# A change to a kernel

A Trainium2 kernel in Tile. Each change is traced through the code before it is run; then its result is given, and at the end why.

## The kernel

This version passes the check below.

~~~python
from contextlib import ExitStack
import concourse.bass as bass
import concourse.tile as tile
from concourse import mybir
from concourse.masks import make_identity
from concourse._compat import with_exitstack
F32 = mybir.dt.float32
U8 = mybir.dt.uint8
I32 = mybir.dt.int32
AF = mybir.ActivationFunctionType
ALU = mybir.AluOpType
AX = mybir.AxisListType
P = 128
LN_EPS = 1e-5
L2_EPS = 1e-12
SCALE = 8.0
MASKED = 1e30
BIG = 3e38
@with_exitstack
def kernel_body(ctx: ExitStack, tc: tile.TileContext, a: dict, out: bass.AP):
    nc = tc.nc
    x, lat = a["x"], a["ctx_1024"]
    B, S, D = x.shape
    M = lat.shape[1]
    wq, wkv, wo = a["L0_xattn_Wq"], a["L0_xattn_Wkv"], a["L0_xattn_Wo"]
    INNER = wq.shape[1]
    DH = 64
    H = INNER // DH
    NC = D // P
    NI = INNER // P
    NT = S // P
    NK = NT + 1
    KEYS = S + M
    E = a["L0_ffn_router_w"].shape[1]
    RH = a["L0_ffn_routed_w1"].shape[2]
    NS, _, SH = a["L0_ffn_shared_w1"].shape
    NRC = RH // P
    NTT = B * NT
    TB = 512
    NTB = B * S // TB
    TPB = TB // P
    NL = 2 * NTT + E - 1
    const = ctx.enter_context(tc.tile_pool(name="const", bufs=1))
    keep = ctx.enter_context(tc.tile_pool(name="keep", bufs=1))
    at = ExitStack()
    ac = at.enter_context(tc.tile_pool(name="ac", bufs=1))
    xs = []
    cs = []
    for b in range(B):
        xt = keep.tile([P, NT, D], F32, name=f"x{b}")
        for g in range(NT // 4):
            nc.sync.dma_start(
                out=xt[:, 4 * g : 4 * g + 4, :],
                in_=x[b, 4 * g * P : (4 * g + 4) * P, :].rearrange("(t p) d -> p t d", p=P),
            )
        xs.append(xt)
        ct = ac.tile([M, D], F32, name=f"c{b}")
        nc.scalar.dma_start(out=ct, in_=lat[b])
        cs.append(ct)
    wkv_sb = ac.tile([P, NC, 2 * INNER], F32, name="wkv_sb")
    nc.scalar.dma_start(out=wkv_sb, in_=wkv.rearrange("(c p) f -> p c f", p=P))
    wq_sb = ac.tile([P, NC, INNER], F32, name="wq_sb")
    nc.scalar.dma_start(out=wq_sb, in_=wq.rearrange("(c p) f -> p c f", p=P))
    wo_sb = ac.tile([P, NI, D], F32, name="wo_sb")
    nc.scalar.dma_start(out=wo_sb, in_=wo.rearrange("(c p) f -> p c f", p=P))
    rw_sb = const.tile([P, NC, E], F32, name="rw_sb")
    nc.scalar.dma_start(out=rw_sb, in_=a["L0_ffn_router_w"].rearrange("(c p) f -> p c f", p=P))
    def column(name):
        t = ac.tile([P, NC], F32, name=f"col_{name}")
        with nc.allow_non_contiguous_dma(reason="a short vector, one element per partition"):
            nc.gpsimd.dma_start(out=t, in_=a[name].rearrange("(c p) -> p c", p=P))
        return t
    def head_column(name):
        t = ac.tile([P, 1], F32, name=f"col_{name}")
        for r in range(P // DH):
            nc.gpsimd.dma_start(
                out=t[r * DH : (r + 1) * DH, :], in_=a[name].rearrange("(d o) -> d o", o=1)
            )
        return t
    def row(pool, name, n):
        t = pool.tile([P, n], F32, name=f"row_{name}")
        nc.gpsimd.dma_start(out=t, in_=a[name].partition_broadcast(P))
        return t
    lxw, lxb = column("L0_xattn_ln_x_w"), column("L0_xattn_ln_x_b")
    llw, llb = column("L0_xattn_ln_l_w"), column("L0_xattn_ln_l_b")
    qs, ks = head_column("L0_xattn_q_scale"), head_column("L0_xattn_k_scale")
    low, lob = row(ac, "L0_xattn_ln_o_w", D), row(ac, "L0_xattn_ln_o_b", D)
    ebias = row(const, "L0_ffn_expert_bias", E)
    ident = const.tile([P, P], F32, name="ident")
    make_identity(nc, ident)
    neghalf = const.tile([P, NT], F32, name="neghalf")
    nc.gpsimd.memset(neghalf, -0.5)
    revidx_i = const.tile([P, E], I32, name="revidx_i")
    nc.gpsimd.iota(revidx_i, pattern=[[-1, E]], base=E, channel_multiplier=0)
    revidx = const.tile([P, E], F32, name="revidx")
    nc.vector.tensor_copy(revidx, revidx_i)
    ones = const.tile([P, P], F32, name="ones")
    nc.gpsimd.memset(ones, 1.0)
    tri = const.tile([P, P], F32, name="tri")
    nc.gpsimd.affine_select(
        out=tri, in_=ones, pattern=[[1, P]], compare_op=ALU.is_gt, fill=0.0, base=0, channel_multiplier=-1
    )
    tileno_i = const.tile([P, NL], I32, name="tileno_i")
    nc.gpsimd.iota(tileno_i, pattern=[[1, NL]], base=0, channel_multiplier=0)
    tileno = const.tile([P, NL], F32, name="tileno")
    nc.vector.tensor_copy(tileno, tileno_i)
    upto = const.tile([P, NL], F32, name="upto")
    nc.vector.tensor_scalar(out=upto, in0=tileno, scalar1=float(P), scalar2=None, op0=ALU.mult)
    mbias = []
    for b in range(B):
        m32 = ac.tile([P, M // 4], I32, name=f"m32_{b}")
        nc.gpsimd.dma_start(out=m32, in_=a["mask"][b].partition_broadcast(P))
        mb = ac.tile([P, M + KEYS], F32, name=f"mbias{b}")
        nc.gpsimd.memset(mb[:, M:KEYS], 0.0)
        for o in (0, KEYS):
            nc.vector.tensor_scalar(
                out=mb[:, o : o + M], in0=m32.bitcast(U8), scalar1=1.0, scalar2=MASKED,
                op0=ALU.subtract, op1=ALU.mult,
            )
        mbias.append(mb)
    dram = ctx.enter_context(tc.tile_pool(name="dram", bufs=1, space=bass.MemoryType.DRAM))
    sorted_x = dram.tile([(NL + 1) * P, D], F32, name="sorted_x")
    sorted_y = dram.tile([NL * P, D], F32, name="sorted_y")
    for i in range(0, (NL + 1) * P, 4 * P):
        nc.sync.dma_start(
            out=sorted_x[i : i + 4 * P, :].rearrange("(p r) d -> p (r d)", p=P), in_=mbias[0][:, M:KEYS]
        )
    h2T = [keep.tile([P, NC, TB], F32, name=f"h2T{i}") for i in range(NTB)]
    h2 = dram.tile([NTT * P, D], F32, name="h2")
    def power(pool, o, v, tag, op, const_):
        n = o.shape[1]
        t = pool.tile([P, NT], F32, tag=tag, name=tag)[: o.shape[0], :n]
        nc.vector.tensor_scalar(out=t, in0=v, scalar1=const_, scalar2=None, op0=op)
        nc.gpsimd.tensor_tensor(out=o, in0=t, in1=neghalf[: o.shape[0], :n], op=ALU.pow)
    with at:
        kvp = at.enter_context(tc.tile_pool(name="kvp", bufs=1))
        big = at.enter_context(tc.tile_pool(name="big", bufs=4))
        prob = at.enter_context(tc.tile_pool(name="prob", bufs=4))
        wk = at.enter_context(tc.tile_pool(name="wk", bufs=2))
        sm = at.enter_context(tc.tile_pool(name="sm", bufs=4))
        ps_tp = at.enter_context(tc.tile_pool(name="ps_tp", bufs=2, space=bass.MemoryType.PSUM))
        ps_po = at.enter_context(tc.tile_pool(name="ps_po", bufs=1, space=bass.MemoryType.PSUM))
        NB = 5
        SCW = NB * TB
        MID = 2 * TB
        def stats(v, mv):
            st = sm.tile([P, nc.vector.BN_STATS_DIM], F32, tag="st", name="st")[: v.shape[0], :]
            nc.vector.bn_stats(out=st, in_=v)
            nc.vector.bn_aggr(out=mv, in_=st)
        kc = kvp.tile([P, NI, 2, M], F32, name="kc")
        nc.gpsimd.memset(kc, 0.0)
        def transposes_of(n):
            return ps_tp.tile([P, 4, P], F32, tag="tp", name=n)
        def normalized(b):
            xt, ct = xs[b], cs[b]
            xhT = big.tile([P, NC, KEYS], F32, tag="big", name="xhT")
            mv = sm.tile([P, NT, 2], F32, name="mv", bufs=2)
            for t in range(NT):
                stats(xt[:, t, :], mv[:, t, :])
            r1 = sm.tile([P, NT], F32, name="r1", bufs=2)
            power(sm, r1, mv[:, :, 1], "ve", ALU.add, LN_EPS)
            v2 = sm.tile([P, NT], F32, name="v2", bufs=2)
            nc.vector.tensor_tensor(out=v2, in0=mv[:, :, 1], in1=r1, op=ALU.mult)
            nc.vector.tensor_tensor(out=v2, in0=v2, in1=r1, op=ALU.mult)
            r2 = sm.tile([P, NT], F32, name="r2", bufs=2)
            power(sm, r2, v2, "ve", ALU.add, LN_EPS)
            nc.vector.tensor_tensor(out=r2, in0=r2, in1=r1, op=ALU.mult)
            for g in range(NT // 4):
                pst = [transposes_of(f"pst{c}") for c in range(NC)]
                for i in range(4):
                    t = 4 * g + i
                    xn = wk.tile([P, D], F32, tag="hn", name="xn", bufs=3)
                    nc.vector.tensor_scalar(
                        out=xn, in0=xt[:, t, :], scalar1=mv[:, t, 0:1], scalar2=r2[:, t : t + 1],
                        op0=ALU.subtract, op1=ALU.mult,
                    )
                    for c in range(NC):
                        nc.tensor.transpose(pst[c][:, i, :], xn[:, c * P : (c + 1) * P], ident)
                for c in range(NC):
                    nc.scalar.activation(
                        xhT[:, c, g * 4 * P : (g + 1) * 4 * P], pst[c].rearrange("p t k -> p (t k)"),
                        AF.Identity, bias=llb[:, c : c + 1], scale=llw[:, c : c + 1],
                    )
            mvc = sm.tile([P, 2], F32, name="mvc")[:M, :]
            stats(ct, mvc)
            rc = sm.tile([P, 1], F32, name="rc")[:M, :]
            power(sm, rc, mvc[:, 1:2], "ve", ALU.add, LN_EPS)
            cn = wk.tile([P, D], F32, tag="hn", name="cn", bufs=3)[:M, :]
            nc.vector.tensor_scalar(
                out=cn, in0=ct, scalar1=mvc[:, 0:1], scalar2=rc, op0=ALU.subtract, op1=ALU.mult
            )
            psc = transposes_of("psc")[:, :NC, :M]
            for c in range(NC):
                nc.tensor.transpose(psc[:, c, :], cn[:, c * P : (c + 1) * P], ident[:M, :M])
            for c in range(NC):
                nc.scalar.activation(
                    xhT[:, c, S:KEYS], psc[:, c, :], AF.Identity,
                    bias=lxb[:, c : c + 1], scale=lxw[:, c : c + 1],
                )
            return xhT
        def project(pp, xhT, cols, w, w0):
            for c in range(NC):
                nc.tensor.matmul(
                    pp, xhT[:, c, cols], w[:, c, w0 : w0 + INNER], start=(c == 0), stop=(c == NC - 1)
                )
        def l2_normed(pp):
            n = pp.shape[0]
            sq = wk.tile([P, INNER], F32, tag="sq", name="sq", bufs=1)[:n, :]
            nc.scalar.activation(sq, pp, AF.Square)
            ss = sm.tile([P, H], F32, name="ss")[:n, :]
            nc.vector.tensor_reduce(
                out=ss, in_=sq.rearrange("p (h d) -> p h d", d=DH), axis=AX.X, op=ALU.add
            )
            rn = sm.tile([P, H], F32, name="rn")[:n, :]
            power(sm, rn, ss, "se", ALU.max, L2_EPS * L2_EPS)
            nn = wk.tile([P, INNER], F32, tag="nn", name="nn", bufs=3)[:n, :]
            nc.vector.tensor_tensor(
                out=nn.rearrange("p (h d) -> p h d", d=DH),
                in0=pp.rearrange("p (h d) -> p h d", d=DH),
                in1=rn.unsqueeze(2).to_broadcast([n, H, DH]),
                op=ALU.mult,
            )
            return nn
        def transposed(nn):
            n = nn.shape[0]
            pt = transposes_of("pt")[:, :, :n]
            for c in range(NI):
                nc.tensor.transpose(pt[:, c, :], nn[:, c * P : (c + 1) * P], ident[:n, :n])
            return pt
        def projections(xhT, ps_pp):
            kT = kvp.tile([P, NI, S], F32, name="kT")
            qT = kvp.tile([P, NI, S], F32, name="qT")
            v = kvp.tile([P, NK, INNER], F32, name="v")
            def bank(n):
                return ps_pp.tile([P, INNER], F32, tag="pp", name="pp")[:n, :]
            late = []
            def finish():
                while late:
                    which, t, nn = late.pop(0)
                    pt = transposed(nn)
                    if t == NT:
                        for r in range(2):
                            rows = slice(r * DH, (r + 1) * DH)
                            nc.vector.tensor_scalar(
                                out=kc[rows, :, r, :], in0=pt[rows, :, :], scalar1=ks[rows, :],
                                scalar2=None, op0=ALU.mult,
                            )
                    elif which == "k":
                        nc.vector.tensor_scalar(
                            out=kT[:, :, t * P : (t + 1) * P], in0=pt, scalar1=ks, scalar2=None, op0=ALU.mult
                        )
                    else:
                        nc.scalar.activation(
                            qT[:, :, t * P : (t + 1) * P], pt, AF.Identity, bias=0.0, scale=qs
                        )
            for t in range(NK):
                cols = slice(t * P, min((t + 1) * P, KEYS))
                n = cols.stop - cols.start
                new = []
                pk = bank(n)
                project(pk, xhT, cols, wkv_sb, 0)
                new.append(("k", t, l2_normed(pk)))
                if t < NT:
                    pq = bank(n)
                    project(pq, xhT, cols, wq_sb, 0)
                    new.append(("q", t, l2_normed(pq)))
                pv = bank(n)
                project(pv, xhT, cols, wkv_sb, INNER)
                nc.scalar.copy(v[:n, t, :], pv)
                finish()
                late.extend(new)
            finish()
            return kT, qT, v
        TG = 2
        GW = TG * P
        NG = NT // TG
        def attended(b, g, oT):
            y_ps = ps_po.tile([P, TB], F32, tag="po", name="y_ps")
            for i in range(TG):
                for c in range(NI):
                    nc.tensor.matmul(
                        y_ps[:, i * D : (i + 1) * D], oT[:, c, i * P : (i + 1) * P], wo_sb[:, c, :],
                        start=(c == 0), stop=(c == NI - 1),
                    )
            y = wk.tile([P, TG, D], F32, tag="y", name="y", bufs=1)
            nc.scalar.copy(y.rearrange("p t d -> p (t d)"), y_ps)
            hns = []
            for i in range(TG):
                t = g * TG + i
                xt = xs[b][:, t, :]
                mv = sm.tile([P, 2], F32, name="mvo")
                stats(y[:, i, :], mv)
                r = sm.tile([P, 1], F32, name="ro")
                power(sm, r, mv[:, 1:2], "ve", ALU.add, LN_EPS)
                yn = wk.tile([P, D], F32, tag="yn", name="yn", bufs=1)
                nc.vector.tensor_scalar(
                    out=yn, in0=y[:, i, :], scalar1=mv[:, 0:1], scalar2=r, op0=ALU.subtract, op1=ALU.mult
                )
                nc.gpsimd.tensor_tensor(out=yn, in0=yn, in1=low, op=ALU.mult)
                nc.gpsimd.tensor_tensor(out=yn, in0=yn, in1=lob, op=ALU.add)
                nc.gpsimd.tensor_tensor(out=xt, in0=xt, in1=yn, op=ALU.add)
                mv2 = sm.tile([P, 2], F32, name="mv2")
                stats(xt, mv2)
                r2 = sm.tile([P, 1], F32, name="r2b")
                power(sm, r2, mv2[:, 1:2], "ve", ALU.add, LN_EPS)
                hn = wk.tile([P, D], F32, tag="hn", name="hn", bufs=3)
                nc.vector.tensor_scalar(
                    out=hn, in0=xt, scalar1=mv2[:, 0:1], scalar2=r2, op0=ALU.subtract, op1=ALU.mult
                )
                nc.sync.dma_start(out=h2[(b * NT + t) * P : (b * NT + t + 1) * P, :], in_=hn)
                hns.append((t, hn))
            def late():
                ph = transposes_of("ph")
                for i, (t, hn) in enumerate(hns):
                    for c in range(NC):
                        nc.tensor.transpose(ph[:, 2 * c + i, :], hn[:, c * P : (c + 1) * P], ident)
                t0 = (b * NT + g * TG) % TPB
                nc.scalar.copy(
                    h2T[(b * NT + g * TG) // TPB][:, :, t0 * P : t0 * P + GW],
                    ph.rearrange("p (c t) k -> p c (t k)", c=NC),
                )
            return late
        def attention(b, kT, qT, v, ps_sc, after):
            steps = [(g, j, i) for g in range(NG) for j in range(NI) for i in range(TG)]
            state = {}
            def scores(u, half):
                g, j, i = steps[u]
                t = g * TG + i
                q = qT[:, j, t * P : (t + 1) * P]
                if half == 0:
                    state["sc", u] = ps_sc.tile([P, SCW], F32, tag="sc", name="sc")
                sc = state["sc", u]
                for r in range(2):
                    rows = slice(r * DH, (r + 1) * DH)
                    o = half * TB + (0 if r == 0 else MID + TB)
                    nc.tensor.matmul(
                        sc[:, o : o + TB], q[rows, :], kT[rows, j, half * TB : (half + 1) * TB],
                        start=True, stop=True,
                    )
                if half == 0:
                    return
                mid = sc[:, MID : MID + TB].rearrange("p (a k) -> p a k", k=M)
                nc.tensor.matmul(mid[:, 0 :: TB // M - 1, :], q, kc[:, j, :, :], start=True, stop=True)
                if i == 0:
                    state["sums", g, j] = sm.tile([P, TG, 2], F32, name="sums")
                for r in range(2):
                    o = 0 if r == 0 else SCW - KEYS
                    p = prob.tile([P, KEYS], F32, tag="p", name="p")
                    nm = sm.tile([P, 1], F32, name="nm")
                    nc.vector.tensor_tensor_reduce(
                        out=p, in0=sc[:, o : o + KEYS], in1=mbias[b][:, M - r * M : M - r * M + KEYS],
                        scale=-SCALE, scalar=BIG, op0=ALU.add, op1=ALU.min, accum_out=nm,
                    )
                    nc.scalar.activation(
                        p, p, AF.Exp, bias=nm, scale=-1.0, accum_out=state["sums", g, j][:, i, r : r + 1]
                    )
                    state["p", u, r] = p
                del state["sc", u]
            def transpose_probs(u, k):
                g, j, i = steps[u]
                cols = slice(i * P, (i + 1) * P)
                if k == 0 and i == 0:
                    for r in range(2):
                        state["pT", g, j, r] = big.tile([P, NK, GW], F32, tag="big", name="pT")
                tp = transposes_of("tp")
                if k < 4:
                    r, c0 = k // 2, 4 * (k % 2)
                    p = state["p", u, r][:, r * M : r * M + S]
                    for c in range(4):
                        nc.tensor.transpose(tp[:, c, :], p[:, (c0 + c) * P : (c0 + c + 1) * P], ident)
                    dst = state["pT", g, j, r][:, c0 : c0 + 4, cols]
                    if k % 2 == 0:
                        nc.scalar.copy(dst, tp)
                    else:
                        nc.vector.tensor_copy(dst, tp)
                else:
                    for r in range(2):
                        p = state.pop(("p", u, r))
                        o = S if r == 0 else 0
                        nc.tensor.transpose(tp[:M, r, :], p[:, o : o + M], ident)
                    for r in range(2):
                        nc.scalar.copy(state["pT", g, j, r][:M, NT, cols], tp[:M, r, :])
            def weighted(g, j, c):
                n = P if c < NT else M
                if c == 0:
                    ri = sm.tile([P, TG, 2], F32, name="ri")
                    nc.vector.reciprocal(ri, state.pop(("sums", g, j)))
                    rw = wk.tile([P, TG, P], F32, tag="rw", name="rw", bufs=1)
                    nc.gpsimd.tensor_copy(
                        rw.rearrange("p t (r d) -> p (t r) d", d=DH),
                        ri.rearrange("p t r -> p (t r)").unsqueeze(2).to_broadcast([P, TG * 2, DH]),
                    )
                    rt = transposes_of("rt")
                    for i in range(TG):
                        nc.tensor.transpose(rt[:, i, :], rw[:, i, :], ident)
                    rb = wk.tile([P, GW], F32, tag="rb", name="rb", bufs=1)
                    nc.scalar.copy(rb, rt[:, :TG, :].rearrange("p t k -> p (t k)"))
                    state["rb"] = rb
                    state["po"] = ps_po.tile([P, TB], F32, tag="po", name="po")[:, :GW]
                po = state["po"]
                for r in range(2):
                    h = 2 * j + r
                    nc.tensor.matmul(
                        po[r * DH : (r + 1) * DH, :], v[:n, c, h * DH : (h + 1) * DH],
                        state["pT", g, j, r][:n, c, :], start=(c == 0), stop=(c == NK - 1),
                    )
                if c == NK - 1:
                    if j == 0:
                        state["oT"] = wk.tile([P, NI, GW], F32, tag="oT", name="oT")
                    nc.vector.tensor_tensor(
                        out=state["oT"][:, j, :], in0=po, in1=state.pop("rb"), op=ALU.mult
                    )
                    for r in range(2):
                        del state["pT", g, j, r]
            jobs = list(after)
            n = len(steps)
            scores(0, 0)
            scores(0, 1)
            for u in range(n + TG):
                if u < n:
                    transpose_probs(u, 0)
                    transpose_probs(u, 1)
                if u + 1 < n:
                    scores(u + 1, 0)
                if u < n:
                    transpose_probs(u, 2)
                    transpose_probs(u, 3)
                if u + 1 < n:
                    scores(u + 1, 1)
                if u < n:
                    transpose_probs(u, 4)
                if jobs:
                    more = jobs.pop(0)()
                    if more:
                        jobs.append(more)
                w = u // TG - 1
                if w >= 0:
                    g, j = divmod(w, NI)
                    half = (NK + 1) // 2
                    for c in range(0, half) if u % TG == 0 else range(half, NK):
                        weighted(g, j, c)
                    if u % TG == TG - 1 and j == NI - 1:
                        oT = state.pop("oT")
                        jobs.append(lambda g=g, oT=oT: attended(b, g, oT))
            return jobs
        left = []
        for b in range(B):
            with tc.manual_schedule(engines={mybir.EngineType.PE}):
                with tc.tile_pool(name="ps_pp", bufs=NB, space=bass.MemoryType.PSUM) as ps_pp:
                    kT, qT, v = projections(normalized(b), ps_pp)
                with tc.tile_pool(name="ps_sc", bufs=1, space=bass.MemoryType.PSUM) as ps_sc:
                    left = attention(b, kT, qT, v, ps_sc, left)
                while b == B - 1 and left:
                    more = left.pop(0)()
                    if more:
                        left.append(more)
    with ExitStack() as ff:
        wr = ff.enter_context(tc.tile_pool(name="wr", bufs=1))
        hp = ff.enter_context(tc.tile_pool(name="hp", bufs=1))
        rp = ff.enter_context(tc.tile_pool(name="rp", bufs=1))
        xp = ff.enter_context(tc.tile_pool(name="xp", bufs=3))
        yp = ff.enter_context(tc.tile_pool(name="yp", bufs=3))
        ps_h = ff.enter_context(tc.tile_pool(name="ps_h", bufs=2, space=bass.MemoryType.PSUM))
        ps_o = ff.enter_context(tc.tile_pool(name="ps_o", bufs=2, space=bass.MemoryType.PSUM))
        ps_t = ff.enter_context(tc.tile_pool(name="ps_t", bufs=2, space=bass.MemoryType.PSUM))
        sw12 = wr.tile([P, NC, 2, SH], F32, name="sw12")
        sw3 = wr.tile([P, SH // P, D], F32, name="sw3")
        for i, n in enumerate(("w1", "w2")):
            for c in range(NC):
                nc.sync.dma_start(out=sw12[:, c, i, :], in_=a[f"L0_ffn_shared_{n}"][0, c * P : (c + 1) * P, :])
        nc.sync.dma_start(out=sw3, in_=a["L0_ffn_shared_w3"][0].rearrange("(c p) f -> p c f", p=P))
        rw12 = wr.tile([P, NC, E, 2, RH], F32, name="rw12")
        rw3 = wr.tile([P, NRC, E, D], F32, name="rw3")
        for e0 in range(0, E, E // 2):
            es = slice(e0, e0 + E // 2)
            for c in range(NC):
                rows = slice(c * P, (c + 1) * P)
                for i, n in enumerate(("w1", "w2")):
                    nc.sync.dma_start(
                        out=rw12[:, c, es, i, :], in_=a[f"L0_ffn_routed_{n}"][es, rows, :].rearrange("e p f -> p e f")
                    )
                nc.sync.dma_start(
                    out=rw3[:, c, es, :], in_=a["L0_ffn_routed_w3"][es, rows, :].rearrange("e p f -> p e f")
                )
        every = [P, NTT, E]
        landed = mybir.DependencyInfo(mybir.DependencyClass.Sync, mybir.DependencyReason.DATA)
        def small(shape, name, dtype=F32, tag=""):
            return rp.tile(shape, dtype, name=name, tag=tag or name)
        def choose():
            pr = ps_h.tile([P, NTT, E], F32, tag="ph0", name="pr")
            for g in range(NTT):
                cols = slice((g % TPB) * P, (g % TPB + 1) * P)
                for c in range(NC):
                    nc.tensor.matmul(
                        pr[:, g, :], h2T[g // TPB][:, c, cols], rw_sb[:, c, :],
                        start=(c == 0), stop=(c == NC - 1),
                    )
            score = small(every, "score")
            nc.vector.tensor_scalar(
                out=score, in0=pr, scalar1=-1.0, scalar2=87.0, op0=ALU.mult, op1=ALU.min
            )
            nc.scalar.activation(score, score, AF.Exp)
            nc.vector.tensor_scalar(out=score, in0=score, scalar1=1.0, scalar2=None, op0=ALU.add)
            nc.vector.reciprocal(score, score)
            sel = small(every, "sel", tag="t0")
            nc.vector.tensor_tensor(
                out=sel, in0=score, in1=ebias.unsqueeze(1).to_broadcast(every), op=ALU.add
            )
            best = small([P, NTT], "best")
            hot = [small(every, f"hot{k}") for k in range(2)]
            for k in range(2):
                nc.vector.tensor_reduce(out=best, in_=sel, axis=AX.X, op=ALU.max)
                nc.vector.tensor_tensor(
                    out=hot[k], in0=sel, in1=best.unsqueeze(2).to_broadcast(every), op=ALU.is_equal
                )
                nc.vector.tensor_tensor(
                    out=hot[k], in0=hot[k], in1=revidx.unsqueeze(1).to_broadcast(every), op=ALU.mult
                )
                nc.vector.tensor_reduce(out=best, in_=hot[k], axis=AX.X, op=ALU.max)
                nc.vector.tensor_tensor(
                    out=hot[k], in0=hot[k], in1=best.unsqueeze(2).to_broadcast(every), op=ALU.is_equal
                )
                if k == 0:
                    nc.vector.scalar_tensor_tensor(
                        out=sel, in0=hot[0], scalar=-BIG, in1=sel, op0=ALU.mult, op1=ALU.add
                    )
            both = small(every, "both", tag="t1")
            nc.vector.tensor_tensor(out=both, in0=hot[0], in1=hot[1], op=ALU.add)
            return score, hot, both
        def place(score, hot, both):
            flat = both.rearrange("p g e -> p (g e)")
            before = ps_h.tile(every, F32, tag="ph1", name="before")
            nc.tensor.matmul(before.rearrange("p g e -> p (g e)"), tri, flat, start=True, stop=True)
            total = ps_h.tile(every, F32, tag="ph0", name="total")
            nc.tensor.matmul(total.rearrange("p g e -> p (g e)"), ones, flat, start=True, stop=True)
            cum = [small(every, f"cum{i}") for i in range(2)]
            nc.vector.tensor_copy(cum[0], total)
            src, step = 0, 1
            while step < NTT:
                dst = 1 - src
                nc.vector.tensor_copy(cum[dst][:, :step, :], cum[src][:, :step, :])
                nc.vector.tensor_tensor(
                    out=cum[dst][:, step:, :], in0=cum[src][:, step:, :], in1=cum[src][:, : NTT - step, :],
                    op=ALU.add,
                )
                src, step = dst, 2 * step
            cum = cum[src]
            more = small([P, E, NTT], "more", tag="t1")
            nc.vector.tensor_tensor(
                out=more, in0=cum[:, NTT - 1, :].unsqueeze(2).to_broadcast([P, E, NTT]),
                in1=upto[:, :NTT].unsqueeze(1).to_broadcast([P, E, NTT]), op=ALU.is_gt,
            )
            ends = [small([P, E], f"ends{i}") for i in range(2)]
            tiles = small([P, E], "tiles")
            nc.vector.tensor_reduce(out=tiles, in_=more, axis=AX.X, op=ALU.add)
            nc.vector.tensor_copy(ends[0], tiles)
            src, step = 0, 1
            while step < E:
                dst = 1 - src
                nc.vector.tensor_copy(ends[dst][:, :step], ends[src][:, :step])
                nc.vector.tensor_tensor(
                    out=ends[dst][:, step:], in0=ends[src][:, step:], in1=ends[src][:, : E - step], op=ALU.add
                )
                src, step = dst, 2 * step
            ends = ends[src]
            past = small([1, NL, E], "past")
            nc.vector.tensor_tensor(
                out=past, in0=ends[:1, :].unsqueeze(1).to_broadcast([1, NL, E]),
                in1=tileno[:1, :].unsqueeze(2).to_broadcast([1, NL, E]), op=ALU.is_le,
            )
            expert = small([1, NL], "expert")
            nc.vector.tensor_reduce(out=expert, in_=past, axis=AX.X, op=ALU.add)
            nc.vector.tensor_scalar(
                out=expert, in0=expert, scalar1=float(E - 1), scalar2=None, op0=ALU.min
            )
            expert_i = small([1, NL], "expert_i", I32)
            nc.vector.tensor_copy(expert_i, expert)
            first = small([P, E], "first")
            nc.vector.tensor_tensor(out=first, in0=ends, in1=tiles, op=ALU.subtract)
            nc.vector.tensor_scalar(out=first, in0=first, scalar1=float(P), scalar2=None, op0=ALU.mult)
            row_ = small(every, "row_")
            nc.vector.tensor_tensor(out=row_, in0=cum, in1=before, op=ALU.add)
            nc.vector.tensor_tensor(out=row_, in0=row_, in1=total, op=ALU.subtract)
            nc.vector.tensor_tensor(
                out=row_, in0=row_, in1=first.unsqueeze(1).to_broadcast(every), op=ALU.add
            )
            rows, gate = [], []
            for k in range(2):
                picked = small(every, "picked", tag="t1")
                nc.vector.tensor_tensor(out=picked, in0=hot[k], in1=row_, op=ALU.mult)
                r = small([P, NTT], f"rows{k}")
                nc.vector.tensor_reduce(out=r, in_=picked, axis=AX.X, op=ALU.add)
                ri = small([P, NTT], f"rows_i{k}", I32)
                nc.vector.tensor_copy(ri, r)
                rows.append(ri)
            for k in range(2):
                nc.vector.tensor_tensor(out=hot[k], in0=hot[k], in1=score, op=ALU.mult)
                gt = small([P, NTT], f"gate{k}")
                nc.vector.tensor_reduce(out=gt, in_=hot[k], axis=AX.X, op=ALU.add)
                gate.append(gt)
            return expert_i, rows, gate
        def shared_hidden(tb):
            gT = hp.tile([P, SH // P, TB], F32, name="gT")
            for f in range(SH // P):
                ph = []
                for i in range(2):
                    pi = ps_h.tile([P, TB], F32, tag=f"ph{i}", name=f"ph{i}")
                    for c in range(NC):
                        nc.tensor.matmul(
                            pi, sw12[:, c, i, f * P : (f + 1) * P], h2T[tb][:, c, :],
                            start=(c == 0), stop=(c == NC - 1),
                        )
                    ph.append(pi)
                sl = yp.tile([P, TB], F32, name="sl", bufs=2)
                nc.scalar.activation(sl, ph[0], AF.Silu)
                nc.vector.tensor_tensor(out=gT[:, f, :], in0=ph[1], in1=sl, op=ALU.mult)
            return gT
        def shared_out(tb, gT):
            for i in range(TPB):
                g = tb * TPB + i
                po = ps_o.tile([P, D], F32, tag="po", name="po2")
                for f in range(SH // P):
                    nc.tensor.matmul(
                        po, gT[:, f, i * P : (i + 1) * P], sw3[:, f, :],
                        start=(f == 0), stop=(f == SH // P - 1),
                    )
                xt = xs[g // NT][:, g % NT, :]
                nc.vector.tensor_tensor(out=xt, in0=po, in1=xt, op=ALU.add)
        def scatter(rows):
            made = []
            for g in range(NTT):
                hg = yp.tile([P, D], F32, tag="yg", name="hg")
                nc.scalar.dma_start(out=hg, in_=h2[g * P : (g + 1) * P, :])
                for k in range(2):
                    ins = nc.gpsimd.indirect_dma_start(
                        out=sorted_x[:, :], out_offset=bass.IndirectOffsetOnAxis(ap=rows[k][:, g : g + 1], axis=0),
                        in_=hg, in_offset=None,
                    ).ins
                    for other in made:
                        tc.declare_no_dep(ins, other, reason="rows of different tokens or choices")
                    made.append(ins)
            return made
        def routed(expert_i, scattered):
            xT, hid, gTs, es = {}, {}, {}, {}
            def enter(j):
                xr = xp.tile([P, D], F32, name="xr")
                ins = nc.sync.dma_start(out=xr, in_=sorted_x[j * P : (j + 1) * P, :]).ins
                for other in scattered:
                    tc.add_manual_dep(ins, other.name, landed, reason="any of them may write its rows")
                pt = ps_t.tile([P, NC, P], F32, tag="pt", name="ptx")
                for c in range(NC):
                    nc.tensor.transpose(pt[:, c, :], xr[:, c * P : (c + 1) * P], ident)
                xT[j] = xp.tile([P, NC, P], F32, name="xT")
                nc.scalar.copy(xT[j], pt)
            def first(j):
                if j % 8 == 0:
                    n = min(8, NL - j)
                    _, vals = nc.values_load_multi_w_load_instructions(
                        expert_i[:1, j : j + n], engines=[mybir.EngineType.PE], min_val=0, max_val=E - 1,
                        skip_runtime_bounds_check_because="a count of at most E ends, cut at E - 1",
                    )
                    for i in range(n):
                        es[j + i] = vals[i]
                ph = ps_h.tile([P, 2, RH], F32, tag=f"ph{j % 2}", name="phr")
                w = rw12.rearrange("p c e i f -> p c (e i f)")
                for c in range(NC):
                    nc.tensor.matmul(
                        ph.rearrange("p i f -> p (i f)"), xT[j][:, c, :],
                        w[:, c, bass.ds(es[j] * (2 * RH), 2 * RH)],
                        start=(c == 0), stop=(c == NC - 1),
                    )
                sl = xp.tile([P, RH], F32, name="slr")
                nc.scalar.activation(sl, ph[:, 0, :], AF.Silu)
                hid[j] = xp.tile([P, RH], F32, name="hid")
                nc.vector.tensor_tensor(out=hid[j], in0=ph[:, 1, :], in1=sl, op=ALU.mult)
            def turn(j):
                pt = ps_t.tile([P, NRC, P], F32, tag="pt", name="ptg")
                for f in range(NRC):
                    nc.tensor.transpose(pt[:, f, :], hid[j][:, f * P : (f + 1) * P], ident)
                gTs[j] = xp.tile([P, NRC, P], F32, name="gTr")
                nc.vector.tensor_copy(gTs[j], pt)
            def second(j):
                po = ps_o.tile([P, D], F32, tag="po", name="por")
                w = rw3.rearrange("p c e d -> p c (e d)")
                for f in range(NRC):
                    nc.tensor.matmul(
                        po, gTs[j][:, f, :], w[:, f, bass.ds(es[j] * D, D)],
                        start=(f == 0), stop=(f == NRC - 1),
                    )
                y = yp.tile([P, D], F32, name="y")
                nc.scalar.copy(y, po)
                nc.sync.dma_start(out=sorted_y[j * P : (j + 1) * P, :], in_=y)
            for j in range(-2, NL + 1):
                if 0 <= j + 2 < NL:
                    enter(j + 2)
                if 0 <= j + 1 < NL:
                    first(j + 1)
                if 0 <= j < NL:
                    turn(j)
                if 0 <= j - 1 < NL:
                    second(j - 1)
        def gather(rows, gate, g):
            xt = xs[g // NT][:, g % NT, :]
            for k in range(2):
                y = yp.tile([P, D], F32, name="yg")
                nc.gpsimd.indirect_dma_start(
                    out=y, out_offset=None, in_=sorted_y[:, :],
                    in_offset=bass.IndirectOffsetOnAxis(ap=rows[k][:, g : g + 1], axis=0),
                )
                nc.vector.scalar_tensor_tensor(
                    out=xt, in0=y, scalar=gate[k][:, g : g + 1], in1=xt, op0=ALU.mult, op1=ALU.add
                )
        def store(g):
            nc.sync.dma_start(
                out=out[g // NT, (g % NT) * P : (g % NT + 1) * P, :], in_=xs[g // NT][:, g % NT, :]
            )
        with tc.manual_schedule(engines={mybir.EngineType.PE}):
            marks = choose()
            gT = shared_hidden(0)
            expert_i, rows, gate = place(*marks)
            scattered = scatter(rows)
            shared_out(0, gT)
            for tb in range(1, NTB // 2):
                shared_out(tb, shared_hidden(tb))
            routed(expert_i, scattered)
            for g in range(NTT):
                gather(rows, gate, g)
            for g in range(NTT // 2):
                store(g)
            for tb in range(NTB // 2, NTB):
                shared_out(tb, shared_hidden(tb))
                for i in range(TPB):
                    store(tb * TPB + i)
_INS = [
    "x", "ctx_1024", "mask_BxS2_bk0",
    "L0_xattn_ln_x_w", "L0_xattn_ln_x_b", "L0_xattn_ln_l_w", "L0_xattn_ln_l_b",
    "L0_xattn_Wq", "L0_xattn_Wkv", "L0_xattn_q_scale", "L0_xattn_k_scale", "L0_xattn_Wo",
    "L0_xattn_ln_o_w", "L0_xattn_ln_o_b",
    "L0_ffn_router_w", "L0_ffn_expert_bias",
    "L0_ffn_shared_w1", "L0_ffn_shared_w2", "L0_ffn_shared_w3",
    "L0_ffn_routed_w1", "L0_ffn_routed_w2", "L0_ffn_routed_w3",
]
def kernel(**inputs):
    import numpy as _np
    import concourse.bacc as _bacc
    import concourse.tile as _tile
    from concourse import mybir as _mybir
    from concourse.bass_utils import run_bass_kernel_spmd as _run
    nc = _bacc.Bacc("TRN2", target_bir_lowering=False, num_devices=1)
    arrays, args = {}, {}
    for name in _INS:
        v = _np.ascontiguousarray(inputs[name])
        if v.dtype == _np.bool_:
            v = v.view(_np.int32)
        arrays[f"in_{name}_dram"] = v
        args[name] = nc.dram_tensor(
            f"in_{name}_dram", v.shape, _mybir.dt.from_np(v.dtype), kind="ExternalInput"
        ).ap()
    args["mask"] = args.pop("mask_BxS2_bk0")
    out = nc.dram_tensor("out_0_dram", arrays["in_x_dram"].shape, F32, kind="ExternalOutput").ap()
    with _tile.TileContext(nc) as tc:
        kernel_body(tc, args, out)
    r = _run(nc, [arrays], core_ids=[0])
    return r.results[0]["out_0_dram"]
~~~

## The check

Each version is built for the chip and then run in the instruction-level simulator with its race detector on. The run must end, and the outputs must be finite and agree with the reference within bounds. A version can fail by a data race, a semaphore race, a deadlock, NaN or inf, wrong values, a read of memory that it has not written, or a refusal by the build. The simulator fills memory that was never written with NaN and refuses most reads of bytes that still belong to an earlier tile. Tile gives a tile its slot at its first write; tiles of one tag take their slots in the order in which the code first writes them, while other ready work may be reordered; a deadlock over slots is found when the kernel is built.

## Change 1, to the kernel above

~~~diff
--- before.py
+++ after.py
@@ -134,8 +134,9 @@
         nc.gpsimd.tensor_tensor(out=o, in0=t, in1=neghalf[: o.shape[0], :n], op=ALU.pow)
     with at:
         kvp = at.enter_context(tc.tile_pool(name="kvp", bufs=1))
-        big = at.enter_context(tc.tile_pool(name="big", bufs=4))
-        prob = at.enter_context(tc.tile_pool(name="prob", bufs=4))
+        xp_ = at.enter_context(tc.tile_pool(name="xp_", bufs=1))
+        big = at.enter_context(tc.tile_pool(name="big", bufs=2))
+        prob = at.enter_context(tc.tile_pool(name="prob", bufs=2))
         wk = at.enter_context(tc.tile_pool(name="wk", bufs=2))
         sm = at.enter_context(tc.tile_pool(name="sm", bufs=4))
         ps_tp = at.enter_context(tc.tile_pool(name="ps_tp", bufs=2, space=bass.MemoryType.PSUM))
@@ -149,11 +150,13 @@
             nc.vector.bn_aggr(out=mv, in_=st)
         kc = kvp.tile([P, NI, 2, M], F32, name="kc")
         nc.gpsimd.memset(kc, 0.0)
+        vc = kvp.tile([P, NI, 2, DH], F32, name="vc")
+        nc.gpsimd.memset(vc, 0.0)
         def transposes_of(n):
             return ps_tp.tile([P, 4, P], F32, tag="tp", name=n)
         def normalized(b):
             xt, ct = xs[b], cs[b]
-            xhT = big.tile([P, NC, KEYS], F32, tag="big", name="xhT")
+            xhT = xp_.tile([P, NC, KEYS + M], F32, name="xhT")
             mv = sm.tile([P, NT, 2], F32, name="mv", bufs=2)
             for t in range(NT):
                 stats(xt[:, t, :], mv[:, t, :])
@@ -193,10 +196,11 @@
             for c in range(NC):
                 nc.tensor.transpose(psc[:, c, :], cn[:, c * P : (c + 1) * P], ident[:M, :M])
             for c in range(NC):
-                nc.scalar.activation(
-                    xhT[:, c, S:KEYS], psc[:, c, :], AF.Identity,
-                    bias=lxb[:, c : c + 1], scale=lxw[:, c : c + 1],
-                )
+                for o in (S, KEYS):
+                    nc.scalar.activation(
+                        xhT[:, c, o : o + M], psc[:, c, :], AF.Identity,
+                        bias=lxb[:, c : c + 1], scale=lxw[:, c : c + 1],
+                    )
             return xhT
         def project(pp, xhT, cols, w, w0):
             for c in range(NC):
@@ -230,7 +234,7 @@
         def projections(xhT, ps_pp):
             kT = kvp.tile([P, NI, S], F32, name="kT")
             qT = kvp.tile([P, NI, S], F32, name="qT")
-            v = kvp.tile([P, NK, INNER], F32, name="v")
+            v = kvp.tile([P, NT, INNER], F32, name="v")
             def bank(n):
                 return ps_pp.tile([P, INNER], F32, tag="pp", name="pp")[:n, :]
             late = []
@@ -264,9 +268,16 @@
                     pq = bank(n)
                     project(pq, xhT, cols, wq_sb, 0)
                     new.append(("q", t, l2_normed(pq)))
-                pv = bank(n)
-                project(pv, xhT, cols, wkv_sb, INNER)
-                nc.scalar.copy(v[:n, t, :], pv)
+                pv = bank(P)
+                project(pv, xhT, slice(t * P, (t + 1) * P), wkv_sb, INNER)
+                if t < NT:
+                    nc.scalar.copy(v[:, t, :], pv)
+                else:
+                    for r in range(2):
+                        rows = slice(r * DH, (r + 1) * DH)
+                        nc.scalar.copy(
+                            vc[rows, :, r, :], pv[rows, :].rearrange("p (j r d) -> p j r d", r=2, d=DH)[:, :, r, :]
+                        )
                 finish()
                 late.extend(new)
             finish()
@@ -341,77 +352,84 @@
                     return
                 mid = sc[:, MID : MID + TB].rearrange("p (a k) -> p a k", k=M)
                 nc.tensor.matmul(mid[:, 0 :: TB // M - 1, :], q, kc[:, j, :, :], start=True, stop=True)
-                if i == 0:
-                    state["sums", g, j] = sm.tile([P, TG, 2], F32, name="sums")
+                if i == 0 and j == 0:
+                    state["sums", g] = sm.tile([P, TG, NI, 2], F32, name="sums", bufs=3)
+                both = prob.tile([P, 2 * KEYS], F32, tag="p", name="p")
+                state["p", u] = both
                 for r in range(2):
                     o = 0 if r == 0 else SCW - KEYS
-                    p = prob.tile([P, KEYS], F32, tag="p", name="p")
+                    p = both[:, r * KEYS : (r + 1) * KEYS]
                     nm = sm.tile([P, 1], F32, name="nm")
                     nc.vector.tensor_tensor_reduce(
                         out=p, in0=sc[:, o : o + KEYS], in1=mbias[b][:, M - r * M : M - r * M + KEYS],
                         scale=-SCALE, scalar=BIG, op0=ALU.add, op1=ALU.min, accum_out=nm,
                     )
                     nc.scalar.activation(
-                        p, p, AF.Exp, bias=nm, scale=-1.0, accum_out=state["sums", g, j][:, i, r : r + 1]
-                    )
-                    state["p", u, r] = p
+                        p, p, AF.Exp, bias=nm, scale=-1.0, accum_out=state["sums", g][:, i, j, r : r + 1]
+                    )
                 del state["sc", u]
-            def transpose_probs(u, k):
+            def transpose_probs(u, r):
                 g, j, i = steps[u]
+                both = state["p", u]
+                if r == 0 and i == 0:
+                    state["pT", g, j] = big.tile([P, 2 * NT + 1, GW], F32, tag="big", name="pT")
+                pT = state["pT", g, j]
                 cols = slice(i * P, (i + 1) * P)
-                if k == 0 and i == 0:
-                    for r in range(2):
-                        state["pT", g, j, r] = big.tile([P, NK, GW], F32, tag="big", name="pT")
-                tp = transposes_of("tp")
-                if k < 4:
-                    r, c0 = k // 2, 4 * (k % 2)
-                    p = state["p", u, r][:, r * M : r * M + S]
+                p = both[:, r * (KEYS + M) : r * (KEYS + M) + S]
+                for k in range(2):
+                    tp = transposes_of("tp")
                     for c in range(4):
-                        nc.tensor.transpose(tp[:, c, :], p[:, (c0 + c) * P : (c0 + c + 1) * P], ident)
-                    dst = state["pT", g, j, r][:, c0 : c0 + 4, cols]
-                    if k % 2 == 0:
+                        nc.tensor.transpose(tp[:, c, :], p[:, (4 * k + c) * P : (4 * k + c + 1) * P], ident)
+                    dst = pT[:, r * NT + 4 * k : r * NT + 4 * k + 4, cols]
+                    if k == 0:
                         nc.scalar.copy(dst, tp)
                     else:
                         nc.vector.tensor_copy(dst, tp)
+            def transpose_context(u):
+                g, j, i = steps[u]
+                tp = transposes_of("tp")
+                nc.tensor.transpose(tp[:, 0, :], state.pop(("p", u))[:, S : S + 2 * M], ident)
+                nc.scalar.copy(state["pT", g, j][:, 2 * NT, i * P : (i + 1) * P], tp[:, 0, :])
+            def weighted(g, j, c):
+                if c == 0:
+                    state["po"] = ps_po.tile([P, TB], F32, tag="po", name="po")[:, :GW]
+                po = state["po"]
+                pT = state["pT", g, j]
+                if c == NT:
+                    nc.tensor.matmul(
+                        po, vc[:, j, :, :].rearrange("p r d -> p (r d)"), pT[:, 2 * NT, :], start=False, stop=True
+                    )
                 else:
                     for r in range(2):
-                        p = state.pop(("p", u, r))
-                        o = S if r == 0 else 0
-                        nc.tensor.transpose(tp[:M, r, :], p[:, o : o + M], ident)
-                    for r in range(2):
-                        nc.scalar.copy(state["pT", g, j, r][:M, NT, cols], tp[:M, r, :])
-            def weighted(g, j, c):
-                n = P if c < NT else M
-                if c == 0:
-                    ri = sm.tile([P, TG, 2], F32, name="ri")
-                    nc.vector.reciprocal(ri, state.pop(("sums", g, j)))
-                    rw = wk.tile([P, TG, P], F32, tag="rw", name="rw", bufs=1)
-                    nc.gpsimd.tensor_copy(
-                        rw.rearrange("p t (r d) -> p (t r) d", d=DH),
-                        ri.rearrange("p t r -> p (t r)").unsqueeze(2).to_broadcast([P, TG * 2, DH]),
-                    )
-                    rt = transposes_of("rt")
-                    for i in range(TG):
-                        nc.tensor.transpose(rt[:, i, :], rw[:, i, :], ident)
-                    rb = wk.tile([P, GW], F32, tag="rb", name="rb", bufs=1)
-                    nc.scalar.copy(rb, rt[:, :TG, :].rearrange("p t k -> p (t k)"))
-                    state["rb"] = rb
-                    state["po"] = ps_po.tile([P, TB], F32, tag="po", name="po")[:, :GW]
-                po = state["po"]
-                for r in range(2):
-                    h = 2 * j + r
-                    nc.tensor.matmul(
-                        po[r * DH : (r + 1) * DH, :], v[:n, c, h * DH : (h + 1) * DH],
-                        state["pT", g, j, r][:n, c, :], start=(c == 0), stop=(c == NK - 1),
-                    )
+                        h = 2 * j + r
+                        nc.tensor.matmul(
+                            po[r * DH : (r + 1) * DH, :], v[:, c, h * DH : (h + 1) * DH],
+                            pT[:, r * NT + c, :], start=(c == 0), stop=False,
+                        )
                 if c == NK - 1:
                     if j == 0:
                         state["oT"] = wk.tile([P, NI, GW], F32, tag="oT", name="oT")
-                    nc.vector.tensor_tensor(
-                        out=state["oT"][:, j, :], in0=po, in1=state.pop("rb"), op=ALU.mult
-                    )
-                    for r in range(2):
-                        del state["pT", g, j, r]
+                    nc.scalar.copy(state["oT"][:, j, :], po)
+                    del state["pT", g, j]
+            def divided(g, oT):
+                ri = sm.tile([P, TG, NI, 2], F32, name="ri", bufs=2)
+                nc.vector.reciprocal(ri, state.pop(("sums", g)))
+                rw = wk.tile([P, TG, NI, P], F32, tag="rw", name="rw", bufs=1)
+                nc.gpsimd.tensor_copy(
+                    rw.rearrange("p t j (r d) -> p (t j r) d", d=DH),
+                    ri.rearrange("p t j r -> p (t j r)").unsqueeze(2).to_broadcast([P, TG * H, DH]),
+                )
+                def late():
+                    for i in range(TG):
+                        rt = transposes_of("rt")
+                        for j in range(NI):
+                            nc.tensor.transpose(rt[:, j, :], rw[:, i, j, :], ident)
+                        rb = wk.tile([P, NI, P], F32, tag="rb", name="rb", bufs=2)
+                        nc.scalar.copy(rb, rt)
+                        dst = oT[:, :, i * P : (i + 1) * P]
+                        nc.gpsimd.tensor_tensor(out=dst, in0=dst, in1=rb, op=ALU.mult)
+                    return lambda: attended(b, g, oT)
+                return late
             jobs = list(after)
             n = len(steps)
             scores(0, 0)
@@ -419,29 +437,27 @@
             for u in range(n + TG):
                 if u < n:
                     transpose_probs(u, 0)
-                    transpose_probs(u, 1)
                 if u + 1 < n:
                     scores(u + 1, 0)
-                if u < n:
-                    transpose_probs(u, 2)
-                    transpose_probs(u, 3)
-                if u + 1 < n:
                     scores(u + 1, 1)
                 if u < n:
-                    transpose_probs(u, 4)
-                if jobs:
-                    more = jobs.pop(0)()
-                    if more:
-                        jobs.append(more)
+                    transpose_probs(u, 1)
                 w = u // TG - 1
                 if w >= 0:
                     g, j = divmod(w, NI)
                     half = (NK + 1) // 2
                     for c in range(0, half) if u % TG == 0 else range(half, NK):
                         weighted(g, j, c)
+                if u < n:
+                    transpose_context(u)
+                if jobs:
+                    more = jobs.pop(0)()
+                    if more:
+                        jobs.append(more)
+                if w >= 0:
                     if u % TG == TG - 1 and j == NI - 1:
                         oT = state.pop("oT")
-                        jobs.append(lambda g=g, oT=oT: attended(b, g, oT))
+                        jobs.append(lambda g=g, oT=oT: divided(g, oT))
             return jobs
         left = []
         for b in range(B):
~~~

### Trace

1. The diff, hunk by hunk.
 - Pools: adds `xp_` (bufs=1); `big` goes 4→2 and `prob` 4→2.
 - Adds `vc`; `xhT` moves to `xp_`, widened by M.
 - The context activations write twice, at S and at KEYS.
 - `v` loses chunk NT, and the context V goes to `vc`.
 - `sums` becomes one tile per g (bufs=3); `p` holds both heads.
 - One `pT` per (g, j) with 2·NT+1 chunks; `transpose_context` is new.
 - `weighted` closes with one 128-row matmul and a scalar copy; the division moves to `divided` and its `late`, ahead of `attended`.
 - The loop now runs `weighted` and `transpose_context` before the job pop.

2. Shapes. The `[P, 4, P]` transposes copied to `kT[:, :, ...]` give NI=4 and INNER=512. `y_ps` is [P, TB] with TG=2 slices, so D=256 and NC=2. The four-chunk transposes give NT=8, S=1024. The two mid blocks match SCW−KEYS=1472 with M=64, KEYS=1088, NK=9.

3. Is the doubled context right? `xhT` is 1152 wide, and the copies fill 1024:1088 and 1088:1152. For t=8, `slice(1024, 1152)` is fully written. `pk` still uses 64 rows. `pv` rows 0:64 and 64:128 hold the same context values. `vc[rows, :, r, :]` takes head 2j+r on its own half, and the memset supplies zeros in the other blocks. Both starts, 0 and 64, are legal partitions, and ScalarE reads PSUM. This agrees with the old arithmetic.

4. Are the probability offsets right? Head 0 occupies 0:1088 with context at 1024:1088. Head 1 occupies 1088:2176 with context first, 1088:1152. `[:, S : S + 2 * M]` is 1024:1152, the two contexts. Head 1 keys start at r·(KEYS+M)=1152 and end at 2176. `pT` chunk 16 gets all 128 partitions, written for both i. The indices hold.

5. Does the last matmul of `weighted` accumulate properly? At c=0 the two heads start on partitions 0:64 and 64:128, different quadrants of one bank. The skill page "PSUM — Partial Sum Buffer" says `first_mm` clears only the bank's quadrants that are written, so neither head clears the other. The c=8 matmul with `start=False` finds bits set across 128×256 and adds. The values are sound.

6. Does SBUF still fit? B is not printed; B=2 is assumed. In bytes:
 - `keep`: 16384+16384=32768.
 - `ac`: 2048+8192+4096+4096+2048+9216, plus about 320 small, =30016.
 - `kvp`: 2048+2048+3·16384=53248.
 - `xp_` 9216, `big` 34816, `prob` 17408.
 - `wk`: 3072+2048+6144+2048+1024+8192+4096+4096=30720.
 These give 208192. `const` is about 2200 to 2460 depending on E, and `sm` about 2180 with 32-byte padding. The total is near 212600 to 212830, against about 208 KiB. It fits narrowly; B, E and any builder constants are unseen, so a refusal for space remains a smaller possibility.

7. `prob` with two slots: p(u+1) is first written at `scores(u + 1, 1)` in trip u, and p(u−1) had its last read in `transpose_context(u - 1)`, earlier on PE. `big` with two slots: the pT of pair W+2 is first written at u=2W+4, while `weighted` of pair W ended at u=2W+3. Both rotate without a cycle.

8. `sums` with three slots: g is read by `divided` at u=8g+10 and g+3 is first written in trip 8g+23. `oT` with two: g is first written at 8g+3, g+2 at 8g+19, and the jobs end long before. Each tag has room.

9. What about `ps_po`, bufs=1, tag "po", shared by `po` in `weighted` and `y_ps` in `attended`? `half` = 5. Even u runs c=0..4 and odd u runs c=5..8, so `po` stays open from an even trip to the end of the next odd trip's `weighted`. Any `y_ps` must come after an odd `weighted`, or before an even one.

10. Run the job queue for b=0. `left` is empty, so `jobs` starts empty.
 - u=9: w=9//2−1=3, j=3; the pop finds nothing; then `divided` for g=0 is appended.
 - u=10: the pop runs `divided`, which returns `late`, appended.
 - u=11: the pop runs `late` (the `rt` transposes), which returns `lambda: attended(b, g, oT)`, appended.
 - u=12: `weighted(1, 1, c)` for c=0..4 comes first; c=0 takes the only po slot. Then `transpose_context(12)`, then the pop runs `attended(0, 0, oT)`, whose first instruction is a PE matmul into a new `y_ps`.
 - u=13: `weighted(1, 1, 5..8)` and only then `nc.scalar.copy(state["oT"][:, j, :], po)`, the last reader of `po`.

11. Can something free the slot in between? `y_ps` needs the release of `po`, which depends on all of its accessors, including the c=5..8 matmuls and the scalar copy. Those matmuls stand behind the `y_ps` matmul on TensorE. The block is under `tc.manual_schedule(engines={mybir.EngineType.PE})`, so PE keeps the written order and the later matmuls cannot be lifted over it. The pool has no second slot, and the tag is identical. The `y_ps` matmul waits for `po`, and `po` waits for matmuls behind it: a cycle.

12. Did the old order have it? There `attended` was appended at u=9 and popped at u=10, ahead of that trip's `weighted` with c=0, when the previous `po` was finished. The two extra job stages shift the call by two trips, keeping the even parity, but the pop now follows `weighted`. The move of the pop past c=0..4 is what puts `y_ps` inside the open group. It happens for every g whose `attended` falls inside the loop, starting at g=0.

13. The remaining place is `divided`'s `late`: GpSimd multiplies `oT` by `rb`, both in SBUF, and `rw` with bufs=1 is read by the `late` of its own g before the next g. No fault is seen there.

14. Weighing: the cycle on the single `ps_po` slot is certain on every schedule with PE in written order, and slot allocation should find it when the kernel is built. A space refusal would be met no later, but the sum stays under the limit. The forecast is a deadlock over the `po` slot at u=12 of the first batch.

Verdict before the run: it deadlocks (chance of passing: 3 in 100).

### Result

The version deadlocked.

~~~text
DeadlockException: Deadlock detected!
Tile y_ps_1322 (needed by I-1323, InstMatmult from kernel.py::292) is waiting for a slot of tag 'po' of pool 'ps_po' (bufs=1); all of that tag's slots are held by po_1308.
If the tiles on a line above must be live at the same time, raise bufs= for their tag or give some of them another tag.
  line 777, in kernel: with _tile.TileContext(nc) as tc:
~~~

## Trying a fix

Steps 9 to 11 found this: y_ps_1322, needed by I-1323, is the y_ps of attended popped at u=12, and po_1308 is the open po filling the one slot of ps_po. The repair pops jobs before weighted, where on an even trip no po is open.

~~~diff
--- before.py
+++ after.py
@@ -443,4 +443,8 @@
                 if u < n:
                     transpose_probs(u, 1)
+                if jobs:
+                    more = jobs.pop(0)()
+                    if more:
+                        jobs.append(more)
                 w = u // TG - 1
                 if w >= 0:
@@ -451,8 +455,4 @@
                 if u < n:
                     transpose_context(u)
-                if jobs:
-                    more = jobs.pop(0)()
-                    if more:
-                        jobs.append(more)
                 if w >= 0:
                     if u % TG == TG - 1 and j == NI - 1:
~~~

Inside the loop attended now falls on u=12, 20 and 28, and for the carried group on u=2 of the next batch, always before the even trip's c=0. The previous po is closed by then, and y_ps is freed by its scalar copy. The jobs left after the last batch also follow a closed po. No tile is added. The narrow SBUF sum of step 6, or a fault hidden behind the deadlock, remains the risk. Chance of passing: 86 in 100.

The patched version passed the check.

The pass confirms that popping `jobs` ahead of `weighted` breaks the slot cycle, and that the other parts of the change hold in the simulator; the patched version was not run on a chip. The patch cures the fault with no added tile. It gives up the new place of the pop: `weighted` no longer comes ahead of the job on PE. `transpose_context` stays after `weighted`.

## Why change 1 failed

A tile that needs the slot of a one-slot tag must not have its first PE access between the first and last PE access of the tile holding that slot: the release waits for all of the holder's accesses, and `tc.manual_schedule` keeps PE in written order. Before the change the same tag was shared safely, since the pop came ahead of `weighted` and `attended` ran at u=10, with the earlier `po` closed.

On a chip. The build stops while the instructions are being ordered, so no program exists and nothing reaches a chip.

The trace in hindsight. The forecast was right. Step 11 decided it, and steps 9 and 10 supply the open interval and the trip. Step 6 assumed B=2 and left a space refusal open; the patched version keeps every allocation and passed, which settles the doubt about space. The same pass settles, for the simulator, the widened `xhT`, the `vc` matmul of step 5 and the rotation counts of steps 7 and 8. Step 12 reaches past the first loop: `attended` for g=3 of the first batch, carried over, would have been popped at u=2 of the next batch, again just after c=0..4.

To carry over. When a change moves a queued job, or adds stages before it, in a loop with hand-kept PE order, list for each tag the trips in which all of its slots are held, and check that no job uses a further tile of that tag on PE while every tile that holds a slot still has a PE access to come.
